# Edge-softmax exponentials of the attention stage kept in PSUM beside the destination offsets, with new cross-engine waits

A Trainium2 kernel in raw Bass, reviewed for correctness before it was run.

## The reference

~~~python
import numpy as np
import jax
import jax.numpy as jnp
def _softmax(x, axis=-1):
    return jax.nn.softmax(x, axis=axis)
def _gelu(x):
    return jax.nn.gelu(x, approximate=True)
def _silu(x):
    return jax.nn.silu(x)
def _sigmoid(x):
    return jax.nn.sigmoid(x)
def _layernorm(x, axis=-1, eps=1e-05):
    m = jnp.mean(x, axis=axis, keepdims=True)
    v = jnp.var(x, axis=axis, keepdims=True)
    return (x - m) / jnp.sqrt(v + eps)
def _scatter_add(tgt, idx, src, axis=0):
    return tgt.at[idx].add(src)
def _segment_sum(src, seg, n):
    return jax.ops.segment_sum(src, seg, n)
kernel_name = 'mk_gnn_ffn_d2_gnn_r32_84ba40'
def setup_inputs(seed: int=0):
    np.random.seed(seed)
    _w = jnp.asarray
    def _rec_inputs():
        import jax
        import jax.numpy as jnp
        _gk = jax.random.key(seed)
        x = -0.0002117 + 1 * jax.random.normal(jax.random.fold_in(_gk, 1), (3125, 256), jnp.float32)
        src = jax.random.randint(jax.random.fold_in(_gk, 2), (50000,), 0, 3125, jnp.int32)
        dst = jax.random.randint(jax.random.fold_in(_gk, 3), (50000,), 0, 3125, jnp.int32)
        _o = jnp.argsort(dst, stable=True)
        src = src[_o]
        dst = dst[_o]
        edge_attr_3 = -1.09012e-05 + 0.99985 * jax.random.normal(jax.random.fold_in(_gk, 12), (50000, 3), jnp.float32)
        edge_weight = jax.random.uniform(jax.random.fold_in(_gk, 14), (50000,), jnp.float32, 0.0, 1)
        return (x, src, dst, edge_attr_3, edge_weight)
    x, src, dst, edge_attr_3, edge_weight = _rec_inputs()
    def _L0_gnn_setup():
        import jax, jax.numpy as jnp
        import numpy as np
        N_NODES = 3125
        key = jax.random.key(seed)
        k = jax.random.split(key, 7)
        N, E, F_IN, F_OUT = (N_NODES, 100000, 256, 256)
        stdv = 1.0 / np.sqrt(F_OUT)
        return {'x': jax.random.normal(k[0], (N, F_IN), dtype=jnp.float32), 'edge_row': jax.random.randint(k[1], (E,), 0, N, dtype=jnp.int32), 'edge_col': jax.random.randint(k[2], (E,), 0, N, dtype=jnp.int32), 'edge_val': jax.random.uniform(k[3], (E,), dtype=jnp.float32), 'weight': jax.random.uniform(k[4], (F_IN, F_OUT), dtype=jnp.float32, minval=-stdv, maxval=stdv), 'learnable_diag': 0.01 * jax.random.normal(k[5], (F_IN,), dtype=jnp.float32), 'bias': jax.random.uniform(k[6], (F_OUT,), dtype=jnp.float32, minval=-stdv, maxval=stdv)}
    _L0_gnn_all = _L0_gnn_setup()
    _L0_gnn_in = {k: v for k, v in _L0_gnn_all.items() if k in ('weight', 'learnable_diag', 'bias')}
    del _L0_gnn_all
    def _L0_ffn_setup():
        import jax, jax.numpy as jnp
        import numpy as np
        B, S, H, F, E, K = (8, 128, 256, 512, 16, 2)
        EPS = 1e-05
        key = jax.random.key(seed)
        ks = jax.random.split(key, 9)
        sc = 0.02
        return {'x': jax.random.normal(ks[0], (B, S, H), dtype=jnp.float32), 'gate_w': jax.random.normal(ks[1], (H, E), dtype=jnp.float32) * sc, 'gate_b': jnp.zeros((E,), dtype=jnp.float32), 'w1': jax.random.normal(ks[2], (E, H, F), dtype=jnp.float32) * sc, 'b1': jnp.zeros((E, F), dtype=jnp.float32), 'w2': jax.random.normal(ks[3], (E, F, H), dtype=jnp.float32) * sc, 'b2': jnp.zeros((E, H), dtype=jnp.float32), 'gamma': jnp.ones((H,), dtype=jnp.float32), 'beta': jnp.zeros((H,), dtype=jnp.float32)}
    _L0_ffn_all = _L0_ffn_setup()
    _L0_ffn_in = {k: v for k, v in _L0_ffn_all.items() if k in ('gate_w', 'gate_b', 'w1', 'b1', 'w2', 'b2', 'gamma', 'beta')}
    del _L0_ffn_all
    def _L1_gnn_setup():
        import jax, jax.numpy as jnp
        import numpy as np
        N = 50000
        E = 12500
        IN = 256
        H = 8
        D = 32
        EF = 3
        key = jax.random.key(seed)
        ks = jax.random.split(key, 8)
        x = jax.random.normal(ks[0], (N, IN), dtype=jnp.float32)
        edge_index = jax.random.randint(ks[1], (2, E), 0, N, dtype=jnp.int64)
        edge_attr = jax.random.normal(ks[2], (E, EF), dtype=jnp.float32)
        W = jax.random.normal(ks[3], (H * D, IN), dtype=jnp.float32) * np.float32(np.sqrt(2.0 / (IN + H * D)))
        a_src = jax.random.normal(ks[4], (H, D), dtype=jnp.float32) * np.float32(np.sqrt(2.0 / (H + D)))
        a_dst = jax.random.normal(ks[5], (H, D), dtype=jnp.float32) * np.float32(np.sqrt(2.0 / (H + D)))
        edge_W = jax.random.normal(ks[6], (H * D, EF), dtype=jnp.float32) * np.float32(np.sqrt(2.0 / (EF + H * D)))
        edge_b = jnp.zeros((H * D,), dtype=jnp.float32)
        bias = jnp.zeros((H * D,), dtype=jnp.float32)
        return {'x': x, 'W': W, 'a_src': a_src, 'a_dst': a_dst, 'edge_W': edge_W, 'edge_b': edge_b, 'bias': bias, 'edge_attr': edge_attr, 'edge_index': edge_index}
    _L1_gnn_all = _L1_gnn_setup()
    _L1_gnn_in = {k: v for k, v in _L1_gnn_all.items() if k in ('W', 'a_src', 'a_dst', 'edge_W', 'edge_b', 'bias')}
    del _L1_gnn_all
    def _L1_ffn_setup():
        import jax, jax.numpy as jnp
        import numpy as np
        C = 256
        HID = 1024
        E = 8
        TEMP = 1.0
        key = jax.random.key(seed)
        ks = jax.random.split(key, 7)
        x = jax.random.normal(ks[0], (8, 512, C), dtype=jnp.float32)
        W1 = jax.random.normal(ks[1], (C, HID), dtype=jnp.float32) * 0.02
        b1 = jnp.zeros((HID,), dtype=jnp.float32)
        Wg = jax.random.normal(ks[2], (HID, E), dtype=jnp.float32) * 0.02
        bg = jnp.zeros((E,), dtype=jnp.float32)
        Wd = jax.random.normal(ks[3], (E, HID, C), dtype=jnp.float32) * 0.02
        bd = jnp.zeros((E, C), dtype=jnp.float32)
        return {'x': x, 'W1': W1, 'b1': b1, 'Wg': Wg, 'bg': bg, 'Wd': Wd, 'bd': bd}
    _L1_ffn_all = _L1_ffn_setup()
    _L1_ffn_in = {k: v for k, v in _L1_ffn_all.items() if k in ('W1', 'b1', 'Wg', 'bg', 'Wd', 'bd')}
    del _L1_ffn_all
    return {'x': x, 'src': src, 'dst': dst, 'edge_attr_3': edge_attr_3, 'edge_weight': edge_weight, 'L0_gnn_weight': _L0_gnn_in['weight'], 'L0_gnn_learnable_diag': _L0_gnn_in['learnable_diag'], 'L0_gnn_bias': _L0_gnn_in['bias'], 'L0_ffn_gate_w': _L0_ffn_in['gate_w'], 'L0_ffn_gate_b': _L0_ffn_in['gate_b'], 'L0_ffn_w1': _L0_ffn_in['w1'], 'L0_ffn_b1': _L0_ffn_in['b1'], 'L0_ffn_w2': _L0_ffn_in['w2'], 'L0_ffn_b2': _L0_ffn_in['b2'], 'L0_ffn_gamma': _L0_ffn_in['gamma'], 'L0_ffn_beta': _L0_ffn_in['beta'], 'L1_gnn_W': _L1_gnn_in['W'], 'L1_gnn_a_src': _L1_gnn_in['a_src'], 'L1_gnn_a_dst': _L1_gnn_in['a_dst'], 'L1_gnn_edge_W': _L1_gnn_in['edge_W'], 'L1_gnn_edge_b': _L1_gnn_in['edge_b'], 'L1_gnn_bias': _L1_gnn_in['bias'], 'L1_ffn_W1': _L1_ffn_in['W1'], 'L1_ffn_b1': _L1_ffn_in['b1'], 'L1_ffn_Wg': _L1_ffn_in['Wg'], 'L1_ffn_bg': _L1_ffn_in['bg'], 'L1_ffn_Wd': _L1_ffn_in['Wd'], 'L1_ffn_bd': _L1_ffn_in['bd']}
def reference(x, src, dst, edge_attr_3, edge_weight, L0_gnn_weight, L0_gnn_learnable_diag, L0_gnn_bias, L0_ffn_gate_w, L0_ffn_gate_b, L0_ffn_w1, L0_ffn_b1, L0_ffn_w2, L0_ffn_b2, L0_ffn_gamma, L0_ffn_beta, L1_gnn_W, L1_gnn_a_src, L1_gnn_a_dst, L1_gnn_edge_W, L1_gnn_edge_b, L1_gnn_bias, L1_ffn_W1, L1_ffn_b1, L1_ffn_Wg, L1_ffn_bg, L1_ffn_Wd, L1_ffn_bd):
    import jax
    import jax.numpy as jnp
    def _L0_gnn_ref(x, edge_row, edge_col, edge_val, weight, learnable_diag, bias):
        import jax, jax.numpy as jnp
        import numpy as np
        N_NODES = 3125
        gathered = edge_val[:, None] * x[edge_col]
        e1 = jax.ops.segment_sum(gathered, edge_row, num_segments=N_NODES)
        e2 = e1 * (learnable_diag + 1.0)
        e4 = x - e2
        out = e4 @ weight + bias
        return out
    def _L0_ffn_ref(x, gate_w, gate_b, w1, b1, w2, b2, gamma, beta):
        import jax, jax.numpy as jnp
        import numpy as np
        B, S, H, F, E, K = (8, 128, 256, 512, 16, 2)
        EPS = 1e-05
        gate_logits = x @ gate_w + gate_b
        topk_vals, topk_idx = jax.lax.top_k(gate_logits, K)
        topk_w = jax.nn.softmax(topk_vals, axis=-1)
        h = jax.nn.relu(jnp.einsum('bsh,ehf->bsef', x, w1) + b1)
        expert_out = jnp.einsum('bsef,efh->bseh', h, w2) + b2
        sel = jnp.take_along_axis(expert_out, topk_idx[:, :, :, None], axis=2)
        moe = jnp.sum(topk_w[..., None] * sel, axis=2)
        y = x + moe
        mu = jnp.mean(y, axis=-1, keepdims=True)
        var = jnp.var(y, axis=-1, keepdims=True)
        return (y - mu) / jnp.sqrt(var + EPS) * gamma + beta
    def _L1_gnn_ref(x, W, a_src, a_dst, edge_W, edge_b, bias, edge_attr, edge_index):
        import jax, jax.numpy as jnp
        import numpy as np
        N = 50000
        E = 12500
        IN = 256
        H = 8
        D = 32
        EF = 3
        n = x.shape[0]
        h = (x @ W.T).reshape(n, H, D)
        src, dst = (edge_index[0], edge_index[1])
        h_src = h[src]
        h_dst = h[dst]
        alpha = jnp.einsum('ehd,hd->eh', h_src, a_src) + jnp.einsum('ehd,hd->eh', h_dst, a_dst)
        enc = jax.nn.relu(edge_attr @ edge_W.T + edge_b).reshape(-1, H, D)
        alpha = alpha + jnp.sum(enc * h_dst, axis=-1)
        alpha = jnp.where(alpha >= 0, alpha, 0.2 * alpha)
        amax = jax.ops.segment_max(alpha, dst, num_segments=n)
        ex = jnp.exp(alpha - amax[dst])
        denom = jax.ops.segment_sum(ex, dst, num_segments=n)
        attn = ex / jnp.maximum(denom[dst], 1e-10)
        out = jax.ops.segment_sum(h_src * attn[..., None], dst, num_segments=n)
        return out.reshape(n, H * D) + bias
    def _L1_ffn_ref(x, W1, b1, Wg, bg, Wd, bd):
        import jax, jax.numpy as jnp
        import numpy as np
        C = 256
        HID = 1024
        E = 8
        TEMP = 1.0
        orig_shape = x.shape
        xf = x.reshape(-1, orig_shape[-1])
        H = jax.nn.gelu(xf @ W1 + b1, approximate=False)
        probs = jax.nn.softmax((H @ Wg + bg) / TEMP, axis=-1)
        assign = jnp.argmax(probs, axis=-1)
        out = jnp.zeros_like(xf)
        for e in range(Wd.shape[0]):
            y = H @ Wd[e] + bd[e]
            sel = (assign == e)[:, None]
            out = out + jnp.where(sel, probs[:, e:e + 1] * y, 0.0)
        return out.reshape(orig_shape)
    edge_index = jnp.stack([src, dst])
    x = x + _L0_gnn_ref(_layernorm(x, axis=-1), src, dst, edge_weight, L0_gnn_weight, L0_gnn_learnable_diag, L0_gnn_bias)
    x = x + _L0_ffn_ref(_layernorm(x, axis=-1)[None], L0_ffn_gate_w, L0_ffn_gate_b, L0_ffn_w1, L0_ffn_b1, L0_ffn_w2, L0_ffn_b2, L0_ffn_gamma, L0_ffn_beta)[0]
    x = x + _L1_gnn_ref(_layernorm(x, axis=-1), L1_gnn_W, L1_gnn_a_src, L1_gnn_a_dst, L1_gnn_edge_W, L1_gnn_edge_b, L1_gnn_bias, edge_attr_3, edge_index)
    x = x + _L1_ffn_ref(_layernorm(x, axis=-1)[None], L1_ffn_W1, L1_ffn_b1, L1_ffn_Wg, L1_ffn_bg, L1_ffn_Wd, L1_ffn_bd)[0]
    return x
_drawn_inputs = setup_inputs
def setup_inputs(seed=0):
    import zlib
    import numpy as np
    out = dict(_drawn_inputs(seed))
    spreads = {'L0_ffn_gate_b': (0.0, 0.317),
     'L0_ffn_b1': (0.0, 0.8),
     'L0_ffn_b2': (0.0, 0.297),
     'L0_ffn_gamma': (1.0, 0.2),
     'L0_ffn_beta': (0.0, 0.1),
     'L1_gnn_edge_b': (0.0, 0.371),
     'L1_gnn_bias': (0.0, 0.1),
     'L1_ffn_b1': (0.0, 0.8),
     'L1_ffn_bg': (0.0, 0.8),
     'L1_ffn_bd': (0.0, 0.8)}
    factors = {'L0_gnn_learnable_diag': 6.414, 'L1_ffn_W1': 7.327, 'L1_ffn_Wg': 7.704, 'L1_ffn_Wd': 8.0}
    for name, (base, spread) in spreads.items():
        noise = np.random.default_rng([zlib.crc32(name.encode()), seed]).standard_normal(out[name].shape)
        drawn = base * np.exp(spread * noise) if base else spread * noise
        out[name] = jnp.asarray(drawn.astype(out[name].dtype))
    for name, factor in factors.items():
        out[name] = (out[name] * factor).astype(out[name].dtype)
    return out
~~~

## The kernel before

This version passed the check below.

Parts that the change does not touch are left out, as marked.

~~~python
import concourse.bass as bass
from concourse import mybir
from concourse.alu_op_type import AluOpType as ALU
from contextlib import ExitStack, contextmanager
F32 = mybir.dt.float32
I32 = mybir.dt.int32
BF16 = mybir.dt.bfloat16
ACT = mybir.ActivationFunctionType
AX = mybir.AxisListType.X
P = 128
N = 3125
C = 256
KC = C // P
NT = (N + P - 1) // P
NPAD = NT * P
E = 50000
EP, EJ = 125, 400
EW = EP // 16 * 16
G = 4
GE = G * P
NG = (E + NT * (GE - 1)) // GE
UE, GU, UQ = 2 * P, 2, G // 2
NU = (E + NT * (UE - 1)) // UE
NUG = (NU + GU - 1) // GU
assert NU == NUG * GU
H, D = 8, 32
# ... lines 27 to 31 left out
EPS = 1e-5
RW = C + 4
DUMP = E + GE
BG = 4
NB = (NUG + BG - 1) // BG
BC, BU = BG * G, BG * GU
ET = 2 * G * P + P
ZROW = NPAD
BIG = 2.0 ** 100
# ... lines 41 to 54 left out
class Pool_:
    def __init__(self, nc, ctx, tag):
        self.nc, self.ctx, self.tag = nc, ctx, tag
    def sb(self, name, shape, dt=F32):
        return self.ctx.enter_context(self.nc.sbuf_tensor(f"{self.tag}_{name}", shape, dt))
    def ps(self, name, shape, dt=F32):
        return self.ctx.enter_context(self.nc.psum_tensor(f"{self.tag}_{name}", shape, dt))
    def sem(self, name):
        sem = self.nc.alloc_semaphore(f"{self.tag}_{name}")
# ... lines 64 to 66 left out
def reuse_semaphores(nc):
    nc.clear_and_free_semaphores(list(spent))
    spent.clear()
    nc.all_engine_barrier()
def bc(ap, at, n):
    shape = list(ap.shape)
    ap = ap.unsqueeze(at)
# ... lines 74 to 100 left out
def window_ends(link, V, total_ps, w, size):
    K = NT
# ... lines 103 to 112 left out
def window_columns(link, V, cst, w, size, window, wide):
    K = NT
# ... lines 115 to 128 left out
def plan_edges(nc, a, A, cst, ek, rec1, tab1, mtab, mask, seen, buckets, starts, gbs, ewz, x, s_x, mean, scale, unsorted, dump):
    K = NT
# ... lines 131 to 153 left out
    with nc.Block() as block:
# ... lines 155 to 204 left out
        def _(dve):
# ... lines 206 to 247 left out
            window_ends(link, V, total_ps[0], w, GE)
            window_columns(link, V, cst, w, GE, cst["ip"][:, 0:1], wide[0]).then_inc(s_wide, 1)
            dve.wait_ge(s_sums, 2)
            dve.wait_ge(s_wide, 1)
            window_ends(link, V, total_ps[1], w, UE)
            window_columns(link, V, cst, w, UE, cst["ip"][:, 0:1], wide[1]).then_inc(s_wide, 1)
            dve.wait_ge(s_wide, 2)
            window_columns(link, V, cst, w, UE, later[:, 0:1], wide[2]).then_inc(s_wide, 1)
            dve.wait_ge(s_row, 1)
            window_rows(link, V, row_ps[0], buckets[0], starts[0], gbs[0][0:1, :], NG, 2 * P)
# ... lines 258 to 264 left out
        def _(pe):
# ... lines 266 to 282 left out
            for k, (to, at, rows) in enumerate(((0, 0, NG), (1, 0, P), (1, P, NU - P))):
                pe.wait_ge(s_wide, k + 1)
                for m in range(2):
                    last = nc.tensor.transpose(row_ps[to][:, m * 2 * P + at:m * 2 * P + at + rows], wide[k][0:rows, m, :],
# ... lines 287 to 404 left out
def message_rows(nc, a, A, cst, n, tab1, starts, buckets, gbs, dump, mtab, etab, segtab, ix1, penn, wts, s_w1, s_wts,
                 x, mean, scale, agg):
    H8 = H
    RO, RL, ES, SR = 4, 7, 8, 3 * BG
# ... lines 409 to 450 left out
    with nc.Block() as block:
        @block.sync
        def _(sp):
# ... lines 454 to 496 left out
            for k in range(2):
                sp.wait_ge(s_segst[k], 16 * ((NB - k + 1) // 2))
        @block.vector
        def _(dve):
# ... lines 501 to 533 left out
            def hots(g):
# ... lines 535 to 537 left out
                V.tensor_tensor(et[g % ES][:, 0:G * P].rearrange("p (q d) -> p q d", q=G), bc(cst["iota"][:], 1, G),
                                bc(rows[:, g % SR, :, 1], 2, P), ALU.is_equal).then_inc(s_hot, 1)
            def messages(g):
                dve.wait_ge(s_mm, g + 1)
                if g >= RS:
                    dve.wait_ge(s_free[g % RS], 16 * G * (g // RS))
                V.tensor_tensor(rw[g % RS][:, :, 0:C], p_m[g % 2][:], bc(rows[:, g % SR, :, 6], 2, C), ALU.mult).then_inc(s_rw, 1)
            def segments(t):
                w = len(groups(t)) * G * H8
# ... lines 547 to 553 left out
            def counts(t):
                w = len(groups(t)) * G
                dve.wait_ge(s_cnt, t + 1)
                V.tensor_scalar(penn[:, t * BC:t * BC + w], p_cnt[:, 0:w], -1.0, BIG, ALU.add, ALU.mult).then_inc(s_penn, 1)
            def own_rows():
                V.tensor_tensor(shift[:], mean[:], scale[:], ALU.mult).then_inc(s_shift, 1)
# ... lines 560 to 608 left out
        def _(pe):
            T = nc.tensor
# ... lines 611 to 682 left out
        def _(act):
            S = nc.scalar
# ... lines 685 to 692 left out
            def replicate(t):
# ... lines 694 to 697 left out
                if t:
                    act.wait_ge(s_line, t)
                S.copy(prep[:, 0:w, :], bc(flat(t)[:, :, 1], 2, H8)).then_inc(s_prep, 1)
                act.wait_ge(s_fields, t + 1)
                if t >= 2:
                    act.wait_ge(s_rct, BG * (t - 1))
                S.copy(rcb[t % 2][:, 0:w, 0:3 * PF].rearrange("p c (i f) -> p c i f", f=PF),
                       bc(fields[t % 2][:, 0:w, :], 2, 3)).then_inc(s_rcb, 1)
            def ids(g):
                if g % BG == 0:
# ... lines 708 to 759 left out
TB = 5
TURNS = NT // TB
HW = H * (D + 1)
HR = C + H
HN = C + H
HP = C + 2 * H
PF = 10
def row_broadcast(sp, to, vec, sem):
    sp.dma_start(to, vec.unsqueeze(0).broadcast_to([P] + list(vec.shape))).then_inc(sem, 16)
SMALL = 9
# ... lines 770 to 809 left out
def nodes0(nc, a, cst, wts, s_wts, x, n, agg, ntab, logits):
# ... lines 811 to 819 left out
    AHEAD, BEHIND = 2, 8
    with nc.Block() as block:
# ... lines 822 to 830 left out
        def _(dve):
# ... lines 832 to 849 left out
            def take(c):
                dve.wait_ge(s_l, (c + 1) * TB)
                V.tensor_tensor(logits[:, c * TB:(c + 1) * TB, :], p_l[:, 0:TB * E0].rearrange("p (t e) -> p t e", e=E0),
                                bc(wts["bg"][:], 1, TB), ALU.add).then_inc(s_took, 1)
            dve.wait_ge(s_wts, 16 * SMALL)
            link(V.tensor_scalar(wts["dg"][:], wts["dg"][:], 1.0, None, ALU.add))
# ... lines 856 to 870 left out
        def _(pe):
            T = nc.tensor
# ... lines 873 to 917 left out
        def _(act):
            S = nc.scalar
# ... lines 920 to 939 left out
def gate(nc, tag, cst, logits, K, keys, weights):
    ranks = len(weights)
    with ExitStack() as ctx:
# ... lines 943 to 946 left out
        with nc.Block() as block:
            @block.vector
            def _(dve):
# ... lines 950 to 967 left out
                else:
                    V.tensor_tensor(logits[:], logits[:], bc(top[0][:], 2, K), ALU.subtract).then_inc(s_arg, 1)
                    dve.wait_ge(s_exp, 1)
                    link(V.tensor_reduce(weights[0], logits[:], AX, ALU.add))
                    link(V.reciprocal(weights[0], weights[0]))
            @block.scalar
            def _(act):
                act.wait_ge(s_arg, 1)
                to = top[1] if ranks == 2 else logits
                nc.scalar.activation(to[:], to[:], ACT.Exp).then_inc(s_exp, 1)
def route(nc, a, cst, keys, ranks, K, S, experts, gather_at, scatter_at, first_load=None):
    J = ranks * NT
# ... lines 980 to 987 left out
    JP = 5
    PARTS = J // JP
# ... lines 990 to 993 left out
    with nc.Block() as block:
# ... lines 995 to 1005 left out
        def _(dve):
# ... lines 1007 to 1031 left out
            for i in range(PARTS):
# ... lines 1033 to 1037 left out
                link(V.tensor_scalar(to[:, :, 2, :], to[:, :, 0, :], cst["ip"][:, 0:1], None, ALU.mult))
                V.tensor_tensor(hot[i % 2][:], bc(cst["iota"][:], 1, JP), bc(lane[:, js], 2, P), ALU.is_equal).then_inc(s_hot, 1)
            link(V.tensor_tensor(cmp, bc(cst["iota"][0:1, 0:S], 2, K), bc(ends[0:1], 1, S), ALU.is_ge))
            link(V.tensor_reduce(gbf[:], cmp, AX, ALU.add))
# ... lines 1042 to 1063 left out
def run_experts(nc, a, cst, tiles, count, experts, gather_at, scatter_at, rows_table, w1, b1t, FC, w2, b2, func, ytable,
                ready, extra):
    RS = 3
    two, slots = range(2), range(RS)
    HB = (FC * P + 511) // 512
# ... lines 1069 to 1072 left out
    s_turned, s_xt, s_hidden, s_ht, s_y, s_ys, s_go, s_own1, s_bias, s_own2 = (
        a.sem(m) for m in ("turned", "xt", "hidden", "ht", "y", "ys", "go", "own1", "bias", "own2"))
    s_rows, s_out = ([a.sem(f"{m}{s}") for s in slots] for m in ("rows", "out"))
    own1, own2 = a.sb("own1", [P, KC, FC * P]), a.sb("own2", [P, FC, C])
    bias = [a.sb(f"bias{s}", [P, FC]) for s in two]
    s_extra = a.sem("extra")
    with nc.Block() as block:
        @block.gpsimd
        def _(pool):
            def gather(t):
                if t >= RS:
                    pool.wait_ge(s_turned, t - RS + 1)
                    pool.sem_inc(s_go, 1)
                nc.gpsimd.indirect_dma_start(
                    rows[t % RS][:], None, rows_table,
                    bass.IndirectOffsetOnAxis(ap=gather_at[:, t:t + 1], axis=0)).then_inc(s_rows[t % RS], 16)
            def scatter(t):
                pool.wait_ge(s_ys, t + 1)
                pool.sem_inc(s_go, 1)
                to = bass.IndirectOffsetOnAxis(ap=scatter_at[:, t:t + 1], axis=0)
                nc.gpsimd.indirect_dma_start(ytable, to, ys[t % RS][:], None).then_inc(s_out[t % RS], 16)
# ... lines 1094 to 1104 left out
        def _(dve):
            V = nc.vector
# ... lines 1107 to 1143 left out
        def _(pe):
            T = nc.tensor
# ... lines 1146 to 1182 left out
        def _(act):
            S = nc.scalar
# ... lines 1185 to 1204 left out
def last_experts(nc, a, cst, tiles, experts, gather_at, scatter_at, table, w2, b2, out, s_w2, s_old):
    RS, YS = 6, 3
# ... lines 1207 to 1210 left out
    turned, y = [a.ps(f"turned{s}", [P, FC1, P]) for s in two], [a.ps(f"y{s}", [P, 512]) for s in two]
    s_turned, s_ht, s_y, s_ys, s_go, s_own2, s_part = (a.sem(m) for m in ("turned", "ht", "y", "ys", "go", "own2", "part"))
    s_rows, s_out = ([a.sem(f"{m}{s}") for s in range(k)] for m, k in (("rows", RS), ("out", YS)))
    with nc.Block() as block:
        @block.gpsimd
        def _(pool):
            def gather(t):
                if t >= RS:
                    pool.wait_ge(s_ys, t - RS + 1)
                    pool.sem_inc(s_go, 1)
                nc.gpsimd.indirect_dma_start(
                    rows[t % RS][:], None, table,
                    bass.IndirectOffsetOnAxis(ap=gather_at[:, t:t + 1], axis=0)).then_inc(s_rows[t % RS], 16)
            def scatter(t):
                pool.wait_ge(s_ys, t + 1)
                pool.sem_inc(s_go, 1)
                nc.gpsimd.indirect_dma_start(
                    out, bass.IndirectOffsetOnAxis(ap=scatter_at[:, t:t + 1], axis=0), ys[t % YS][:], None,
# ... lines 1229 to 1241 left out
        def _(dve):
            V = nc.vector
# ... lines 1244 to 1273 left out
        def _(pe):
            T = nc.tensor
# ... lines 1276 to 1299 left out
        def _(act):
            S = nc.scalar
# ... lines 1302 to 1310 left out
def nodes1(nc, a, cst, A, wts, s_wts, x, n_table, ytable, wt, hparts, hdram, acc):
    two = range(2)
    got = [[a.sb(f"got{r}{c}", [P, TB, C])[:] for c in range(TURNS)] for r in two]
    got.append([acc[:, c * TB:(c + 1) * TB, 0:C] for c in range(TURNS)])
    n2 = [a.sb(f"n2{s}", [P, TB, C]) for s in two]
    w, av, minus = a.sb("w", [P, KC, HP]), a.sb("av", [P, 2, C]), a.sb("minus", [P, P], BF16)
# ... lines 1317 to 1328 left out
    with nc.Block() as block:
# ... lines 1330 to 1350 left out
        def _(dve):
# ... lines 1352 to 1379 left out
            for k, to in ((0, w[:, :, H + C:HP]), (1, w[:, :, 0:H])):
                link(V.tensor_tensor(tmp[:], w[:, :, H:H + C], bc(av[:, k, :], 1, KC), ALU.mult))
                link(V.tensor_reduce(to, tmp[:].rearrange("p k (h d) -> p k h d", d=D), AX, ALU.add))
            dve.sem_inc(s_wa, 1)
# ... lines 1384 to 1392 left out
        def _(pe):
            T = nc.tensor
# ... lines 1395 to 1442 left out
        def _(act):
            S = nc.scalar
# ... lines 1445 to 1470 left out
            def clear(i):
                S.copy(acc[:, i, :], none[:]).then_inc(s_clear, 1)
            act.wait_ge(s_pw, 1)
            S.copy(w[:, :, H:H + C], p_w[:]).then_inc(s_w, 1)
# ... lines 1475 to 1498 left out
def ffn0(nc, cst, A, wts, s_w1, x, ntab, logits, wt):
    ytab = nc.dram_tensor("ytab0", (2 * NPAD + S0 * P, C), F32, kind="Internal").ap()
# ... lines 1501 to 1532 left out
HT = F1 + C + 1
CT = 4
CTURNS = (NT + CT - 1) // CT
def hidden1(nc, a, cst, A, x, acc, front):
# ... lines 1537 to 1551 left out
    s_store, s_bi, s_back, s_hr = (a.sem(m) for m in ("store", "bi", "back", "hr"))
    s_kept = [a.sem(f"kept{s}") for s in range(RS)]
    def tiles(c):
        return range(c * CT, min(c * CT + CT, NT))
    def wide(c):
        return len(tiles(c)) * P
    with nc.Block() as block:
        @block.sync
        def _(sp):
# ... lines 1561 to 1573 left out
            def store_units(m):
                lo, hi, at = tiles(m // 2)[0], tiles(m // 2)[-1] + 1, m % 2 * half * P
                sp.wait_ge(s_hr, (m + 1) * half)
                sp.dma_start(table[lo * P:hi * P, at:at + half * P].rearrange("(t p) f -> p t f", p=P),
                             hr[m % RS][:, 0:hi - lo, :]).then_inc(s_kept[m % RS], 16)
            store_x(0)
            store_x(1)
# ... lines 1581 to 1586 left out
            for k in range(RS):
                sp.wait_ge(s_kept[k], 16 * ((2 * CTURNS - k + RS - 1) // RS))
        @block.vector
        def _(dve):
            link, V = Chain(dve, s_chain), nc.vector
            sums = acc[:].rearrange("p t (h d) -> p t h d", d=D + 1)
            def node(i):
                to = part[i % 2]
                link(V.tensor_tensor(to[:].rearrange("p (h d) -> p h d", d=D), sums[:, i, :, 0:D],
                                     bc(den[:, i, :], 2, D), ALU.mult))
                link(V.tensor_tensor(to[:], to[:], bi[:], ALU.add))
                link(V.tensor_tensor(x[:, i, :], x[:, i, :], to[:], ALU.add))
# ... lines 1599 to 1605 left out
            def units_back(j):
                c, m, f = j // FC1, j // half, j % half
                dve.wait_ge(s_back, j + 1)
                if f == 0 and m >= RS:
                    dve.wait_ge(s_kept[m % RS], 16 * (m // RS))
                V.tensor_copy(hr[m % RS][:, 0:len(tiles(c)), f * P:(f + 1) * P],
                              p_r[j % 2][:, 0:wide(c)].rearrange("p (t m) -> p t m", m=P)).then_inc(s_hr, 1)
            link(V.tensor_scalar(den[:], sums[:, :, :, D], 1e-10, None, ALU.max))
            link(V.reciprocal(den[:], den[:]))
# ... lines 1615 to 1631 left out
            dve.wait_ge(s_l, CTURNS)
            link(V.tensor_tensor(logits[:], p_l[:, 0:NT * E1].rearrange("p (t e) -> p t e", e=E1), bc(bg[:], 1, NT), ALU.add))
        @block.tensor
        def _(pe):
            T = nc.tensor
# ... lines 1637 to 1644 left out
            def hidden(j):
# ... lines 1646 to 1649 left out
                for k in range(KC):
                    last = T.matmul(p_h[j % 2][:, 0:wide(c)], w1[:, k, f * P:(f + 1) * P], xt[c % 2][:, k, 0:wide(c)],
                                    start=(k == 0), stop=(k == KC - 1))
                last.then_inc(s_h, 1)
# ... lines 1654 to 1661 left out
            def gates(j):
                c, f = j // FC1, j % FC1
                pe.wait_ge(s_ht, j + 1)
                if f == 0 and c:
                    pe.wait_ge(s_flip, c)
                T.matmul(p_g[0:E1, 0:wide(c)], wg[:, f, :], ht[j % 2][:, 0:wide(c)], start=(f == 0),
                         stop=(f == FC1 - 1)).then_inc(s_g, 1)
            def back(c):
# ... lines 1670 to 1692 left out
        def _(act):
            S = nc.scalar
# ... lines 1695 to 1700 left out
            def units(j):
                c, f = j // FC1, j % FC1
                act.wait_ge(s_h, j + 1)
                if j >= 2:
                    act.wait_ge(s_back, j - 1)
                    act.wait_ge(s_g, j - 1)
                S.activation(ht[j % 2][:, 0:wide(c)], p_h[j % 2][:, 0:wide(c)], ACT.Gelu, bias=b1t[:, f:f + 1]).then_inc(s_ht, 1)
            def flips(c):
                act.wait_ge(s_g, (c + 1) * FC1)
                if c >= 2:
                    act.wait_ge(s_l, c - 1)
                S.copy(flip[c % 2][:, 0:wide(c)], p_g[0:E1, 0:wide(c)]).then_inc(s_flip, 1)
            act.wait_ge(s_b1, 1)
            S.copy(b1t[:], p_l[:, 0:FC1]).then_inc(s_bt, 1)
# ... lines 1715 to 1735 left out
def attention(nc, a, cst, etab, segtab, ewz, ix1, penn, gb, keep, hparts, hdram, acc, spare):
    RS, SE, TS = 12, 10, 4
    two = range(2)
    LAG = 7
    BK = BU + 1
    ids, turns = a.sb("ids", [P, NU + 1]), a.sb("turns", [P, H * BK + 1], BF16)
    tops, ahead = (a.sb(m, [P, H, BK], BF16) for m in ("tops", "ahead"))
    hz = [a.sb(f"hz{s}", [P, ET], BF16) for s in range(SE)]
    seg = [a.sb(f"seg{s}", [P, 2, P], BF16) for s in two]
    hot = [a.sb(f"hot{s}", [P, G, P]) for s in two]
    rows = a.sb("rows", [P, RS, G, HR])
    enc = [a.sb(f"enc{s}", [P, G, C]) for s in two]
    al = [a.sb(f"al{s}", [P, BC, H]) for s in two]
    run, back = a.sb("run", [P, P]), a.sb("back", [P, P], BF16)
    cand = a.sb("cand", [P, BC, H])
    ntop = [a.sb(f"ntop{s}", [P, H, BK], BF16) for s in two]
    fall = [a.sb(f"fall{s}", [P, H]) for s in two]
    total = [a.sb(f"total{s}", [P, HW])[:] for s in two] + [lent[:, 0:HW] for lent in spare]
    ex = [a.sb(f"ex{s}", [P, BC, H]) for s in two]
    msg = [a.sb(f"msg{s}", [P, G, HW]) for s in two]
    p_h = a.ps("p_h", [P, G, C])
    p_z = a.ps("p_z", [P, G, C])
    p_acc = [a.ps(f"p_acc{s}", [P, 512]) for s in two]
    p_adst = a.ps("p_adst", [P, 512])
    p_top = a.ps("p_top", [P, 512])
    p_line, p_back, a_top, a_edge = (p_top[:, k * P:(k + 1) * P] for k in range(4))
    (s_z, s_enc, s_h, s_prod, s_red, s_adst, s_al, s_line, s_chain, s_rb, s_back, s_backc, s_top, s_new, s_fall, s_edge,
     s_dif, s_ex, s_msg, s_wide, s_acc, s_add, s_go, s_weight, s_kept) = (a.sem(m) for m in (
         "z", "enc", "h", "prod", "red", "adst", "al", "line", "chain", "rb", "back", "backc", "top", "new", "fall", "edge",
         "dif", "ex", "msg", "wide", "acc", "add", "go", "weight", "kept"))
    s_rows, s_hz, s_seg = ([a.sem(f"{m}{s}") for s in range(k)] for m, k in (("rows", RS), ("hz", SE), ("seg", 2)))
    def groups(t):
        return range(t * BG, min(t * BG + BG, NUG))
    def hot_of(g, q):
        return hz[g % SE][:, q * P:(q + 1) * P]
    def hott_of(g, q):
        return hz[g % SE][:, (G + q) * P:(G + q + 1) * P]
    with nc.Block() as block:
        @block.sync
        def _(sp):
            for g in range(NUG):
                t = g // BG
                if g % BG == 0:
                    w = len(groups(t)) * G * H
                    if t >= 2:
                        sp.wait_ge(s_rb, t - 1)
                    sp.dma_start(seg[t % 2][0:w], segtab[t, 0:w]).then_inc(s_seg[t % 2], 16)
                if g >= SE:
                    sp.wait_ge(s_wide, g - SE + 1)
                    sp.wait_ge(s_edge, (g - SE) // BG + 1)
                sp.dma_start(hz[g % SE][:], etab[g]).then_inc(s_hz[g % SE], 16)
        @block.gpsimd
        def _(pool):
            for g in range(NUG):
                if g >= RS:
                    pool.wait_ge(s_msg, g - RS + 1)
                for q in range(G):
                    nc.gpsimd.indirect_dma_start(
# ... lines 1794 to 1796 left out
        def _(pe):
            T = nc.tensor
            own = {}
            def own_tiles(g):
                own[g] = []
                for u in range(g * GU, (g + 1) * GU):
                    b = pe.value_load(gb[0:1, u:u + 1], min_val=0, max_val=NT - 1)
                    own[g].append(hparts[:, bass.ds(b, 1), :, :].rearrange("p a k c -> p (a k) c"))
            def encoders(g):
                pe.wait_ge(s_hz[g % SE], 16 * (g // SE + 1))
                if g:
                    pe.wait_ge(s_enc, g)
                for i in range(G // 2):
                    last = T.matmul(p_z[:, 2 * i:2 * i + 2, :], hz[g % SE][:, 2 * G * P:ET], ewz[:, 2 * i:2 * i + 2, :],
                                    start=True, stop=True)
                last.then_inc(s_z, 1)
            def destinations(g):
                if g:
                    pe.wait_ge(s_prod, g)
                for q in range(G):
                    for k in range(3):
                        last = T.matmul(p_h[:, q, :], hott_of(g, q), own[g][q // UQ][:, k, H:HN], start=(k == 0), stop=(k == 2))
                last.then_inc(s_h, 1)
            def offsets(g):
                if g >= BG:
                    pe.wait_ge(s_al, g // BG)
                for q in range(G):
                    c = g % BG * G + q
                    for k in range(3):
                        last = T.matmul(p_adst[:, c * H:(c + 1) * H], hott_of(g, q), own[g][q // UQ][:, k, 0:H],
                                        start=(k == 0), stop=(k == 2))
                last.then_inc(s_adst, 1)
            def line(t):
                w = len(groups(t)) * G * H
                pe.wait_ge(s_al, t + 1)
                T.transpose(p_line[0:w, 0:P], al[t % 2][:].rearrange("p c h -> p (c h)")[:, 0:w],
                            cst["ident"][:]).then_inc(s_line, 1)
            def turn_back(t):
                w = len(groups(t)) * G * H
                pe.wait_ge(s_rb, t + 1)
                T.transpose(p_back[:, 0:w], run[0:w, :], cst["ident"][0:w, 0:w]).then_inc(s_back, 1)
            def tops(t):
                pe.wait_ge(s_backc, t + 1)
                for g in groups(t):
                    for q in range(G):
                        c = g % BG * G + q
                        last = T.matmul(a_top[:, c * H:(c + 1) * H], hot_of(g, q), back[:, c * H:(c + 1) * H],
                                        start=True, stop=True)
                last.then_inc(s_top, 1)
            def edge_tops(t):
                pe.wait_ge(s_new, t + 1)
# ... lines 1848 to 1853 left out
            def sums(g):
                pe.wait_ge(s_msg, g + 1)
                pe.wait_ge(s_wide, g + 1)
                pe.wait_ge(s_weight, g + 1)
                for u in range(g * GU, (g + 1) * GU):
                    if u >= 2:
                        pe.wait_ge(s_add, u - 1)
                    for r in range(UQ):
                        q = u % GU * UQ + r
                        last = T.matmul(p_acc[u % 2][:, 0:HW], hot[g % 2][:, q, :], msg[g % 2][:, q, :],
                                        start=(r == 0), stop=(r == UQ - 1))
                    last.then_inc(s_acc, 1)
            own_tiles(0)
            encoders(0)
            destinations(0)
            for s in range(NUG + LAG + 3):
                t, j = s // BG, s % BG
                if j == 0 and 0 < t <= NB:
                    line(t - 1)
                if j == 1 and 0 < t <= NB:
                    tops(t - 1)
                if s < NUG:
                    offsets(s)
                if s + 1 < NUG:
                    own_tiles(s + 1)
                    encoders(s + 1)
                    destinations(s + 1)
                if j == 0 and 0 < t <= NB:
                    turn_back(t - 1)
                if j == 1 and 0 < t <= NB:
                    edge_tops(t - 1)
                if 0 <= s - LAG - 1 < NUG:
                    sums(s - LAG - 1)
        @block.scalar
        def _(act):
            S = nc.scalar
            def encodings(g):
                act.wait_ge(s_z, g + 1)
                if g >= 2:
                    act.wait_ge(s_red, g - 1)
                S.activation(enc[g % 2][:], p_z[:], ACT.Relu).then_inc(s_enc, 1)
            def weights(g):
                t, j = g // BG, g % BG
                if j == 0:
                    act.wait_ge(s_ex, t + 1)
                if g >= 2:
                    act.wait_ge(s_acc, (g - 1) * GU)
                S.copy(msg[g % 2][:].rearrange("p q (h d) -> p q h d", d=D + 1)[:, :, :, D:D + 1],
                       ex[t % 2][:, j * G:(j + 1) * G, :].unsqueeze(3)).then_inc(s_weight, 1)
            def widen(g):
                act.wait_ge(s_hz[g % SE], 16 * (g // SE + 1))
                if g >= 2:
                    act.wait_ge(s_acc, (g - 1) * GU)
                S.copy(hot[g % 2][:], hz[g % SE][:, 0:G * P].rearrange("p (q d) -> p q d", q=G)).then_inc(s_wide, 1)
            def copy_back(t):
                w = len(groups(t)) * G * H
                act.wait_ge(s_back, t + 1)
                S.copy(back[:, 0:w], p_back[:, 0:w]).then_inc(s_backc, 1)
            def falls(t):
                act.wait_ge(s_new, t + 1)
                S.activation(fall[t % 2][:], fall[t % 2][:], ACT.Exp).then_inc(s_fall, 1)
            def keep_totals(g):
                for u in range(g * GU, (g + 1) * GU):
                    b = act.value_load(gb[0:1, u:u + 1], min_val=0, max_val=NT - 1)
                    act.wait_ge(s_add, u + 1)
                    if u:
                        act.wait_ge(s_kept, u)
                    S.copy(acc[:, bass.ds(b, 1), :].rearrange("p a c -> p (a c)"), total[u % TS][:]).then_inc(s_kept, 1)
            def exponents(t):
                w = len(groups(t)) * G
                act.wait_ge(s_dif, t + 1)
                S.activation(ex[t % 2][:, 0:w], al[t % 2][:, 0:w], ACT.Exp).then_inc(s_ex, 1)
            encodings(0)
            widen(0)
            for s in range(NUG + LAG + 3):
                t, j = s // BG, s % BG
                if 0 <= s - LAG - 3 < NUG:
                    keep_totals(s - LAG - 3)
                if s + 1 < NUG:
                    encodings(s + 1)
                if j == 0 and 0 < t <= NB:
                    copy_back(t - 1)
                if j == 1 and 0 < t <= NB:
                    falls(t - 1)
                if j == 2 and 0 < t <= NB:
                    exponents(t - 1)
                if 0 <= s - LAG < NUG:
                    weights(s - LAG)
                if 0 < s - LAG < NUG:
                    widen(s - LAG)
            act.wait_ge(s_kept, NU)
        @block.vector
        def _(dve):
            link, V = Chain(dve, s_chain), nc.vector
            def same_windows():
                link(V.memset(ids[:], 1.0))
                link(V.tensor_copy(ids[:, 1:NU + 1], keep[:]))
                link(V.tensor_tensor(keep[:], ids[:, 1:NU + 1], ids[:, 0:NU], ALU.is_equal))
            def products(g):
# ... lines 1953 to 1956 left out
                dve.wait_ge(s_prod, g + 1)
                V.tensor_reduce(al[t % 2][:, j * G:(j + 1) * G, :].rearrange("p q h -> p (q h)"),
                                e[:].rearrange("p q (h d) -> p (q h) d", h=H), AX, ALU.add).then_inc(s_red, 1)
            def alphas(t):
                gs = groups(t)
                w, at = len(gs) * G, slice(gs[0] % RS, gs[0] % RS + len(gs))
                to = al[t % 2][:, 0:w]
                dve.wait_ge(s_red, gs[-1] + 1)
                dve.wait_ge(s_adst, gs[-1] + 1)
                link(V.tensor_tensor(to, to, p_adst[:, 0:w * H].rearrange("p (c h) -> p c h", h=H), ALU.add))
                for g in gs:
                    dve.wait_ge(s_rows[g % RS], 16 * G * (g // RS + 1))
# ... lines 1969 to 1976 left out
            def maxima(t):
                gs = groups(t)
                n, w = len(gs) * GU, len(gs) * G
                top, of = ntop[t % 2], turns[:, 0:H * BK].rearrange("p (h k) -> p h k", k=BK)
                link(V.tensor_scalar(of[:, :, 1:n + 1], bc(keep[:, t * BU:t * BU + n], 1, H), -1.0, 2.0 * BIG, ALU.add, ALU.mult))
                if n < BU:
                    link(V.memset(of[:, :, n + 1], -2.0 * BIG))
                dve.wait_ge(s_top, t + 1)
                link(V.tensor_tensor(cand[:, 0:w], a_top[:, 0:w * H].rearrange("p (c h) -> p c h", h=H),
                                     bc(penn[:, t * BC:t * BC + w], 2, H), ALU.add))
                link(V.tensor_reduce(tops[:, :, 1:n + 1].rearrange("p h u -> p u h"),
                                     cand[:, 0:w].rearrange("p (u q) h -> p u h q", q=UQ), AX, ALU.max))
                link(V.tensor_tensor_scan(ahead[:].rearrange("p h k -> p (h k)"), turns[:, 0:H * BK],
                                          tops[:].rearrange("p h k -> p (h k)"), 0.0, ALU.add, ALU.max))
                link(V.tensor_tensor_scan(top[:].rearrange("p h k -> p (h k)")[:, ::-1], turns[:, 1:H * BK + 1][:, ::-1],
                                          ahead[:].rearrange("p h k -> p (h k)")[:, ::-1], 0.0, ALU.add, ALU.max))
                link(V.scalar_tensor_tensor(fall[t % 2][:], tops[:, :, 0], turns[:, 1:2], top[:, :, 1], ALU.add,
                                            ALU.subtract))
                V.tensor_copy(tops[:, :, 0], top[:, :, n]).then_inc(s_new, 1)
                dve.wait_ge(s_new, t + 1)
            def differences(t):
                w = len(groups(t)) * G
                dve.wait_ge(s_edge, t + 1)
                V.tensor_tensor(al[t % 2][:, 0:w], al[t % 2][:, 0:w], a_edge[:, 0:w * H].rearrange("p (c h) -> p c h", h=H),
                                ALU.subtract).then_inc(s_dif, 1)
            def messages(g):
                t, j = g // BG, g % BG
                dve.wait_ge(s_ex, t + 1)
                if g >= 2:
                    dve.wait_ge(s_acc, (g - 1) * GU)
                V.tensor_tensor(msg[g % 2][:].rearrange("p q (h d) -> p q h d", d=D + 1)[:, :, :, 0:D],
                                rows[:, g % RS, :, 0:C].rearrange("p q (h d) -> p q h d", d=D),
                                bc(ex[t % 2][:, j * G:(j + 1) * G, :], 3, D), ALU.mult).then_inc(s_msg, 1)
            def gathered(u):
                t, j = u // BU, u % BU
                last, to = total[(u - 1) % TS], total[u % TS]
                if u >= TS:
                    dve.wait_ge(s_kept, u - TS + 1)
                if j == 0:
                    dve.wait_ge(s_fall, t + 1)
                    link(V.tensor_tensor(to[:].rearrange("p (h d) -> p h d", d=D + 1),
                                         last[:].rearrange("p (h d) -> p h d", d=D + 1), bc(fall[t % 2][:], 2, D + 1), ALU.mult))
                    dve.wait_ge(s_acc, u + 1)
                    V.tensor_tensor(to[:], to[:], p_acc[u % 2][:, 0:HW], ALU.add).then_inc(s_add, 1)
                else:
                    dve.wait_ge(s_acc, u + 1)
                    V.scalar_tensor_tensor(to[:], last[:], keep[:, u:u + 1], p_acc[u % 2][:, 0:HW], ALU.mult,
                                           ALU.add).then_inc(s_add, 1)
                dve.wait_ge(s_add, u + 1)
            same_windows()
            link(V.memset(tops[:], -BIG))
            link(V.memset(turns[:], -2.0 * BIG))
            link(V.memset(total[TS - 1][:], 0.0))
            for s in range(NUG + LAG + 3):
                t, j = s // BG, s % BG
                if s < NUG:
                    products(s)
                if j == 0 and 0 < t <= NB:
                    segments(t - 1)
                if j == 1 and 0 < t <= NB:
                    maxima(t - 1)
                if j == 2 and 0 < t <= NB:
                    differences(t - 1)
                if 0 <= s - LAG - 2 < NUG:
                    for u in range((s - LAG - 2) * GU, (s - LAG - 1) * GU):
                        gathered(u)
                if 0 <= s - LAG < NUG:
                    messages(s - LAG)
                if s < NUG and (j == BG - 1 or s == NUG - 1):
                    alphas(t)
def build(nc, A, out):
    spent.clear()
    with ExitStack() as ctx:
# ... lines 2050 to 2058 left out
        tab1 = nc.dram_tensor("tab1", (E + GE, 8), F32, kind="Internal").ap()
        mtab = nc.dram_tensor("mtab", (DUMP + 3 * BG * GE, RW), F32, kind="Internal").ap()
        ntab = nc.dram_tensor("ntab", (NPAD, C), F32, kind="Internal").ap()
        hdram = nc.dram_tensor("hdram", (NPAD + P, HR), F32, kind="Internal").ap()
        etab = nc.dram_tensor("etab", (NUG, P, ET), BF16, kind="Internal").ap()
        segtab = nc.dram_tensor("segtab", (NB, P, 2, P), BF16, kind="Internal").ap()
        x = top.sb("x", [P, NT, C])
        with ExitStack() as cx:
# ... lines 2067 to 2103 left out
            reuse_semaphores(nc)
            acc = Pool_(nc, cx, "sum").sb("acc", [P, NT, HW])
            with ExitStack() as c0:
                hparts = Pool_(nc, c0, "heads").sb("parts", [P, NT, 3, HN], BF16)
                with ExitStack() as c1:
                    nodes1(nc, Pool_(nc, c1, "upd1"), cst, A, wts, s_wts, x, ntab, ytab, wt, hparts, hdram, acc)
                with ExitStack() as c1:
                    attention(nc, Pool_(nc, c1, "att"), cst, etab, segtab, ewz, ix1, penn, gb[1], buckets[1], hparts, hdram, acc,
                              [wts["wn"][:].rearrange("p k c -> p (k c)"), wts["gabe"][:].rearrange("p r c -> p (r c)")])
            reuse_semaphores(nc)
            f = Pool_(nc, cx, "ffn1")
            front = dict(wt=f.sb("wt", [P, NT]), w2=f.sb("w2", [P, E1, FC1, C]), b2b=f.sb("b2b", [P, E1, C]),
                         logits=f.sb("logits", [P, NT, E1]), s_w2=f.sem("w2"),
                         table=nc.dram_tensor("htab", (NPAD, HT), F32, kind="Internal").ap())
            with ExitStack() as c0:
                hidden1(nc, Pool_(nc, c0, "hid1"), cst, A, x, acc, front)
            ffn1(nc, cst, out, front)
_INS = ['x', 'src', 'dst', 'edge_attr_3', 'edge_weight', 'L0_gnn_weight', 'L0_gnn_learnable_diag', 'L0_gnn_bias',
# ... lines 2122 to 2124 left out
_OUT = ((N, C), 'float32')
def kernel(**inputs):
# ... lines 2127 to 2131 left out
    for name in _INS:
        a = np.ascontiguousarray(inputs[name])
        arrays[f"in_{name}"] = a
        args[name] = nc.dram_tensor(f"in_{name}", a.shape, mybir.dt.from_np(a.dtype), kind="ExternalInput").ap()
    out = nc.dram_tensor("out_dram", _OUT[0], F32, kind="ExternalOutput").ap()
# ... lines 2137 to 2140 left out
~~~

## The change

The attention stage now writes each batch's exponentials twice from ScalarE: once into spare columns of the `p_adst` bank as `p_ex`, once into the SBUF tile `ex`. VectorE multiplies the gathered rows by the PSUM copy, so `messages` has only one SBUF tensor input and contends less with GpSimd's gathers, while ScalarE's `weights` still reads the SBUF copy. Since `p_ex` shares a bank with the offsets that TensorE writes, waits on `s_msg`, `s_adst` and `s_ex` give each engine its own turn in that bank. A new semaphore `s_exc` counts the SBUF copy.

~~~diff
--- before.py
+++ after.py
@@ -1757,13 +1757,14 @@
     p_z = a.ps("p_z", [P, G, C])
     p_acc = [a.ps(f"p_acc{s}", [P, 512]) for s in two]
     p_adst = a.ps("p_adst", [P, 512])
     p_top = a.ps("p_top", [P, 512])
+    p_ex = [p_adst[:, (s + 1) * BC * H:(s + 2) * BC * H].rearrange("p (c h) -> p c h", h=H) for s in two]
     p_line, p_back, a_top, a_edge = (p_top[:, k * P:(k + 1) * P] for k in range(4))
     (s_z, s_enc, s_h, s_prod, s_red, s_adst, s_al, s_line, s_chain, s_rb, s_back, s_backc, s_top, s_new, s_fall, s_edge,
-     s_dif, s_ex, s_msg, s_wide, s_acc, s_add, s_go, s_weight, s_kept) = (a.sem(m) for m in (
+     s_dif, s_ex, s_exc, s_msg, s_wide, s_acc, s_add, s_go, s_weight, s_kept) = (a.sem(m) for m in (
          "z", "enc", "h", "prod", "red", "adst", "al", "line", "chain", "rb", "back", "backc", "top", "new", "fall", "edge",
-         "dif", "ex", "msg", "wide", "acc", "add", "go", "weight", "kept"))
+         "dif", "ex", "exc", "msg", "wide", "acc", "add", "go", "weight", "kept"))
     s_rows, s_hz, s_seg = ([a.sem(f"{m}{s}") for s in range(k)] for m, k in (("rows", RS), ("hz", SE), ("seg", 2)))
     def groups(t):
         return range(t * BG, min(t * BG + BG, NUG))
     def hot_of(g, q):
@@ -1819,8 +1820,10 @@
                 last.then_inc(s_h, 1)
             def offsets(g):
                 if g >= BG:
                     pe.wait_ge(s_al, g // BG)
+                if g > LAG:
+                    pe.wait_ge(s_msg, g - LAG)
                 for q in range(G):
                     c = g % BG * G + q
                     for k in range(3):
                         last = T.matmul(p_adst[:, c * H:(c + 1) * H], hott_of(g, q), own[g][q // UQ][:, k, 0:H],
@@ -1894,9 +1897,9 @@
                 S.activation(enc[g % 2][:], p_z[:], ACT.Relu).then_inc(s_enc, 1)
             def weights(g):
                 t, j = g // BG, g % BG
                 if j == 0:
-                    act.wait_ge(s_ex, t + 1)
+                    act.wait_ge(s_exc, t + 1)
                 if g >= 2:
                     act.wait_ge(s_acc, (g - 1) * GU)
                 S.copy(msg[g % 2][:].rearrange("p q (h d) -> p q h d", d=D + 1)[:, :, :, D:D + 1],
                        ex[t % 2][:, j * G:(j + 1) * G, :].unsqueeze(3)).then_inc(s_weight, 1)
@@ -1921,9 +1924,11 @@
                     S.copy(acc[:, bass.ds(b, 1), :].rearrange("p a c -> p (a c)"), total[u % TS][:]).then_inc(s_kept, 1)
             def exponents(t):
                 w = len(groups(t)) * G
                 act.wait_ge(s_dif, t + 1)
-                S.activation(ex[t % 2][:, 0:w], al[t % 2][:, 0:w], ACT.Exp).then_inc(s_ex, 1)
+                act.wait_ge(s_adst, min((t + 1) * BG + 3, NUG))
+                S.activation(p_ex[t % 2][:, 0:w], al[t % 2][:, 0:w], ACT.Exp).then_inc(s_ex, 1)
+                S.activation(ex[t % 2][:, 0:w], al[t % 2][:, 0:w], ACT.Exp).then_inc(s_exc, 1)
             encodings(0)
             widen(0)
             for s in range(NUG + LAG + 3):
                 t, j = s // BG, s % BG
@@ -2000,14 +2005,15 @@
                 V.tensor_tensor(al[t % 2][:, 0:w], al[t % 2][:, 0:w], a_edge[:, 0:w * H].rearrange("p (c h) -> p c h", h=H),
                                 ALU.subtract).then_inc(s_dif, 1)
             def messages(g):
                 t, j = g // BG, g % BG
-                dve.wait_ge(s_ex, t + 1)
+                dve.wait_ge(s_ex, min((g + LAG - 2) // BG, NB))
+                dve.wait_ge(s_adst, min(g + LAG + 1, NUG))
                 if g >= 2:
                     dve.wait_ge(s_acc, (g - 1) * GU)
                 V.tensor_tensor(msg[g % 2][:].rearrange("p q (h d) -> p q h d", d=D + 1)[:, :, :, 0:D],
                                 rows[:, g % RS, :, 0:C].rearrange("p q (h d) -> p q h d", d=D),
-                                bc(ex[t % 2][:, j * G:(j + 1) * G, :], 3, D), ALU.mult).then_inc(s_msg, 1)
+                                bc(p_ex[t % 2][:, j * G:(j + 1) * G, :], 3, D), ALU.mult).then_inc(s_msg, 1)
             def gathered(u):
                 t, j = u // BU, u % BU
                 last, to = total[(u - 1) % TS], total[u % TS]
                 if u >= TS:
~~~

## The check

The check is the build for the chip, then a run in the instruction-level simulator with its race detector on. The run must end, and the outputs must be finite and agree with the reference within bounds. The ways it can end:

A. it passes
B. a data race: two accesses to the same memory (SBUF, PSUM or DRAM) that nothing orders, a PSUM bank conflict among them
C. a semaphore race: a wait that different increments can meet, or an increment or clear that is not ordered with a wait and can change what the wait sees
D. deadlock or hang: instructions wait on each other for ever, whether the build finds the cycle, the simulator stops, or the run times out
E. NaN or inf turns up in an output or on the way
F. wrong values: finite, but they differ from the reference by more than the check allows
G. a read of memory that was never written or still holds another tile's data, or an access out of bounds
H. the build refuses the kernel: no space, an operand or instruction that the hardware rules do not allow, or a check of the builder such as low-precision accumulation
I. the chip stops the program with an error

## The review, before the run

Constants: NUG = 110, BG = 4, NB = 28, LAG = 7, BC*H = 128. `p_adst` is one 2 KiB bank. Columns 0:128 hold offsets, 128:256 `p_ex[0]` and 256:384 `p_ex[1]`. All 128 partitions are used, so every quadrant is shared. The Trainium skill's PSUM page says that two engines in one bank and quadrant collide even on disjoint columns. Four access streams must therefore be ordered pairwise across engines: PE `offsets(g)` at step g, DVE `alphas(t)` at step 4t+3 (step 109 for the last batch, t = 27), ACT `exponents(t)` at step 4t+6, and DVE `messages(g)` at step g+7.

**messages against offsets.** `messages(g)` waits `s_adst >= min(g+8, 110)`, so offsets 0..g+7 are done. `offsets(g+8)` waits `s_msg >= g+1`. Closed for every g.

**exponents against messages.** `exponents(t)` waits `s_adst >= 4t+7`. For t >= 1, `offsets(4t+6)` has itself waited `s_msg >= 4t-1`, so messages through 4t-2 are done. `messages(4t-1)` waits `s_ex >= (4t+4)//4 = t+1`. Closed in the steady state. In the tail the `min(..., NUG)` caps the wait, so `messages(102)` before `exponents(26)`, and `messages(103..106)` before `exponents(27)`, rest on VectorE's program order ahead of `differences`. That is thinner but probably accepted.

**alphas against the others.** `offsets(4t+4)` waits `s_al >= t+1`. For t < 27, `alphas(t)` follows `messages(4t-5)` or, for t = 1, `messages(0)`, which has waited for `exponents(t-1)`; `alphas(27)`, issued at step 109, comes before `differences(26)`, whose `s_dif` `exponents(26)` waits for. `exponents(t)` follows `s_dif`. Closed.

**offsets against exponents.** `exponents(t)` must follow `offsets(4t+6)`, and its `s_adst` wait ensures that. It must also precede `offsets(4t+7)`. For t >= 1 that holds: `offsets(4t+7)` waits `s_msg >= 4t`, so `messages(4t-1)` is done, and it waited `s_ex >= t+1`.

For t = 0 the chain would need a message numbered -1. `offsets(7)` meets `if g > LAG:` with 7 > 7, which is false, and the wait would be `s_msg >= 0` anyway. Its remaining waits are these:
- its own `s_al >= 1`;
- earlier on PE, `edge_tops(0)` on `s_new >= 1`;
- `encoders(7)` on `s_enc >= 7`, meaning `encodings(6)` at ACT step 5;
- `destinations(7)` on `s_prod >= 7`, meaning `products(6)`, which VectorE issues before `differences(0)`.

All of these come before `exponents(0)`; none depends on it. In the other direction, `exponents(0)` waits only for `s_adst >= 7`, so offsets 0..6. PE writing columns 96:128 and ACT writing columns 128:256 of the same bank are unordered.

The timing is close too. After `s_prod` reaches 7, PE runs twelve 256-column matmuls and then `offsets(7)`. VectorE meanwhile runs a 1024-element reduce and a short subtract, then ACT runs the exponential. Both reach the bank after one to two microseconds. This place deserves the least trust.

**`al` reuse.** The second activation also reads `al[t % 2]` but signals `s_exc`, which VectorE never waits on. The reduce of `products(4t+8)` overwrites that tile. The visible cover is ScalarE order: `encodings(4t+8)` follows `exponents(t)`, and the products should need it, though their wait lines are not shown. Second suspicion.

**Deadlock.** At step s, PE waits for `messages(s-8)` from VectorE step s-1. That message needs `offsets(s-1)` and sums from PE step s-2. `messages(4t-1)` needs `exponents(t)`, whose `differences(t)` comes earlier in the same VectorE step. No cycle found. Final targets are `s_adst` 110 and `s_ex` 28, both reached.

**Semaphore ownership.** Each waited semaphore has one incrementing engine: `s_ex` and `s_exc` ACT, `s_adst` PE, `s_msg` DVE.

**Operands.** ACT writes fp32 to PSUM, the multiply has one PSUM input, and column 384 fits within 512. No new bank is allocated.

**Values.** A matmul with `start=True` clears bits, not data, so `p_ex` survives later offsets. Both copies are the same exponential of the same input. Each `p_ex` half is overwritten two batches later, after its readers. No unwritten read appears.

Chances: A 13%, B 80%, C 1%, D 2%, E 0.5%, F 1%, G 1%, H 1%, I 0.5%.
Forecast: B.

## The result

The version failed with a data race.

~~~text
PsumBankConflict: PSUM bank conflict (core 0): Activation WRITE(att_p_adst) and the earlier PE WRITE(att_p_adst) both use PSUM bank 6, partitions 0-31, and nothing orders them: the earlier instruction is PE instruction #3641 and engine Activation is only synchronized with PE instructions through #3621. Two engines may not access one 2048-byte PSUM bank within the same 32-partition quadrant at the same time, reads included and whether or not their bytes overlap (here partitions 0-127 on PE and 0-127 on Activation): the bank is one single-ported RAM per partition and the hardware does not arbitrate. On trn2 the NEFF runs to completion and NRT reports TRAINIUM_NC_ERROR_TYPE_PSUM_COLLISION (NRT_EXEC_COMPLETED_WITH_ERR, code 1004), a colliding read can return corrupted data and a colliding Activation or DVE write is mostly dropped; measured for every pairing of a PE write, an Activation read or write and a DVE read or write in one block, clean across quadrants and across banks. Order the two with a semaphore wait, or put them on different banks. (neuron-cc's scheduler fences such pairs, in a pass concourse does not run; Tile serializes the accesses to each PSUM bank.)
Prior Instruction I-31291 :  PE Matmult out=[dt.float32@att_p_adst_set+112:[[512, 128], [1, 8]]] in=[dt.bfloat16@heads_parts_set:R[PE_tmp_31289][[19800, 128], [1, 8]], dt.bfloat16@att_hz7_set+768:[[1152, 128], [1, 128]]] start_tensor_calc=False stop_tensor_calc=False tile_size=(128, 128) tile_position=(0, 0) 
Current Instruction I-45674 : ACT Activation wait:S[att_adst]>=7 out=[dt.float32@att_p_adst_set+128:[[512, 128], [1, 128]]] in=[dt.float32@att_al0_set:[[128, 128], [1, 128]], 0, 1, 0] func=ActivationFunctionType.Exp  update:S[att_ex]++1
~~~

## The repair

A later version passed the same check. Against the failing version:

~~~diff
--- before.py
+++ after.py
@@ -1815,18 +1815,20 @@
                 if g:
                     pe.wait_ge(s_prod, g)
                 for q in range(G):
                     for k in range(3):
                         last = T.matmul(p_h[:, q, :], hott_of(g, q), own[g][q // UQ][:, k, H:HN], start=(k == 0), stop=(k == 2))
                 last.then_inc(s_h, 1)
             def offsets(g):
                 if g >= BG:
                     pe.wait_ge(s_al, g // BG)
+                if g == LAG:
+                    pe.wait_ge(s_ex, 1)
                 if g > LAG:
                     pe.wait_ge(s_msg, g - LAG)
                 for q in range(G):
                     c = g % BG * G + q
                     for k in range(3):
                         last = T.matmul(p_adst[:, c * H:(c + 1) * H], hott_of(g, q), own[g][q // UQ][:, k, 0:H],
                                         start=(k == 0), stop=(k == 2))
                 last.then_inc(s_adst, 1)
             def line(t):
~~~

## Why

The change gave one PSUM bank a second writer. `p_adst` is `[P, 512]` fp32, which is one 2 KiB bank. TensorE writes the offsets into columns 0 to 127. The new `p_ex` puts ScalarE's exponentials into columns 128 to 383 of the same bank, on the same partitions. Disjoint columns do not help: the tool's message counts any two engines in one bank and quadrant, "whether or not their bytes overlap".

**Which two instructions.** The Activation carries `wait:S[att_adst]>=7` and writes at `+128`, the start of `p_ex[0]`. Its wait is `min((t + 1) * BG + 3, NUG)`, which is 7 only for t = 0, so it is the first activation of `exponents(0)`.

The matmul writes eight columns at `+112`. That is c = 14, so g % 4 = 3 and q = 2. It reads `att_hz7`, so g % 10 = 7. The groups that fit are 7, 27, 47 and so on. From group 8 on, `offsets` waits for messages that themselves come after `exponents(0)`, so the group is 7. With `start_tensor_calc=False stop_tensor_calc=False` it is the k = 1 matmul.

**The last point of order.** ACT issues `encodings(7)` before `exponents(0)` in step 6, and that waits `s_z >= 8`, the end of `encoders(7)`. On PE, 12 matmuls of `destinations(7)` follow. The q = 2, k = 1 matmul of `offsets(7)` is then the 8th of its group. That makes 12 + 8 = 20, exactly 3641 − 3621, if each matmul takes one number and the waits take none.

**Why nothing orders them.** `exponents(t)` must fall between `offsets(4t+6)` and `offsets(4t+7)`. Its own `s_adst` wait gives the first half. The second half is indirect: `offsets(4t+7)` waits `s_msg >= 4t`, so `messages(4t-1)` is done, and that message waited `s_ex >= (4t+4)//4 = t+1`.

For t = 0 there is no `messages(-1)`. `if g > LAG:` is false at g = 7, and a wait for `s_msg >= 0` would be empty anyway. What `offsets(7)` does wait for is `s_al >= 1`, and before it in PE order come `s_prod >= 7`, `s_enc >= 7` and `s_new >= 1`. All of these can be met before `exponents(0)` runs. In the failing run PE had recorded its write first.

**The repair.** Two lines, `if g == LAG:` and `pe.wait_ge(s_ex, 1)`, make `offsets(7)` wait for the PSUM activation of `exponents(0)`. Together with the `s_adst >= 7` wait this fixes the order in both directions. It supplies the missing first link and is a cure, not a way round the check. The rest of that diff is context.

It adds no cycle. `exponents(0)` needs `offsets(0..6)`, `encoders(7)` through `encodings(7)`, and `differences(0)`, which needs `edge_tops(0)` from PE step 5. All of these stand before `offsets(7)` in PE order.

**What else the passing run shows.** The `al` tile, which the second activation reads while only `s_exc` counts it, is untouched by the repair. So are the tail waits capped by `NUG`. The check accepted both.

The evidence does not show whether the two writes would overlap in time on silicon.

## On a chip

Yes, if the two writes overlap in time: the tool's message and the Trainium skill's page "PSUM — Partial Sum Buffer" both say that the hardware does not arbitrate, that the run ends with status 1004 and that a colliding ScalarE write is mostly dropped, which would leave wrong exponentials in `p_ex[0]` for the first batch. The page notes that a TensorE write against a ScalarE write at disjoint columns was measured on one host only. Nothing shown measures this kernel on a chip.

## The review in hindsight

The review named the fault and chose the right letter. The deciding step was to write the order of `offsets(4t+7)` after `exponents(t)` as a chain through `messages(4t-1)`, and then to put t = 0 into it: "For t = 0 the chain would need a message numbered -1." It then listed the `s_al`, `s_new`, `s_enc` and `s_prod` waits in front of `offsets(7)` and argued that none depends on `exponents(0)`. It left out `s_hz`, `s_backc` and `s_rb`, which do not depend on it either. The tool named this pair: ScalarE on columns 128:256, as the review said, and a matmul on columns 112:120, inside the review's 96:128.

One statement is too narrow. "`exponents(0)` waits only for `s_adst >= 7`" leaves out `s_dif`, and also `encodings(7)` earlier on ACT, which carries the order as far as `encoders(7)`. Neither reaches `offsets(7)`, so the conclusion stands. The timing estimate was not needed: the message rests on what orders the two writes, not on how close they come.

The second suspicion, the `al` reuse, was left open because the wait lines of `products` are not shown. The check accepted it unchanged in the later version.

## What to carry to other kernels

When data of one engine moves into a PSUM bank that another engine reads or writes in the same 32-partition quadrant, order every pair of engines in that bank and quadrant in both directions, disjoint columns included. Where an order is borrowed through a third engine's semaphore in a software pipeline, put the first trip into the formula: if the link would be trip −1, or the wait value is 0, that link gives the first trip no order. Unless another wait orders it, give that trip its own wait on the direct producer, and check that the producer needs nothing that stands later in the waiter's queue.
